# A change to a kernel

A Trainium2 kernel in raw Bass. Each change is traced through the code before it is run; then its result is given, and at the end why.

## The inputs

From the reference program:

~~~python
kernel_name = 'mk_recurrent_d2_jaxref_r8_6fe09d'
~~~

The reference program's inputs, by name, type and shape:

~~~text
L0_attn_x: float32 [2, 512, 256]
L0_attn_norm_scale: float32 [256]
L0_attn_in_proj_w: float32 [256, 1284]
L0_attn_conv_weight: float32 [4, 512]
L0_attn_conv_bias: float32 [512]
L0_attn_A_log: float32 [4]
L0_attn_dt_bias: float32 [4]
L0_attn_D: float32 [512]
L0_attn_out_proj_w: float32 [512, 256]
L0_ffn_gate_w: float32 [8, 256]
L0_ffn_fc1_w: float32 [8, 704, 256]
L0_ffn_fc2_w: float32 [8, 704, 256]
L0_ffn_proj_w: float32 [8, 256, 704]
L1_attn_Wq: float32 [2048, 256]
L1_attn_Wk: float32 [512, 256]
L1_attn_Wv: float32 [512, 256]
L1_attn_Wo: float32 [256, 2048]
L1_ffn_gamma: float32 [256]
L1_ffn_beta: float32 [256]
L1_ffn_weight: float32 [256, 256]
L1_ffn_bias: float32 [256]
L1_ffn_alpha: float32 [256]
~~~

## The kernel

This version passes the check below. Parts that the changes do not touch are left out, as marked.

~~~python
import concourse.bass as bass
from concourse import mybir
from contextlib import ExitStack
F32 = mybir.dt.float32
F32R = mybir.dt.float32r
BF16 = mybir.dt.bfloat16
U32 = mybir.dt.uint32
P = 128
BATCH, SEQ, C = 2, 512, 256
T = BATCH * SEQ
NT = T // P
TB = SEQ // P
KC = C // P
HALF = SEQ
DI, NH = 512, 4
NCH = DI // P
PROJ = 2 * DI + NH + 2 * P
DT0 = 2 * DI
B0, C0 = DT0 + NH, DT0 + NH + P
TAPS = 4
E, I = 8, 704
FULL = I // P
TAIL = I - FULL * P
NTAIL = E * TAIL // P
WM = 3 * C
FC2, PJ = C, 2 * C
H, KVH, HD = 32, 8, 64
GQ = H // KVH
GW = GQ * HD + 2 * HD
NR = GQ + 1
PAIRS = BATCH * GQ // 2
NCOL = P * TB * (TB + 1) // 2
PARAMS = {}
# ... lines 34 to 38 left out
NPARAM = _at
NCONST = 3 * P + E
NCOMB = E + NTAIL
MASKED = -1e30
PROJS = [("ssm", m) for m in range(NCH)] + [("B", 0), ("C", 0)] + [("gate", m) for m in range(NCH)]
POFF = [P * j * (j + 1) // 2 for j in range(TB)]
SCORES = [[(0, 3, 0)], [(0, 2, 0), (0, 0, 3 * P)], [(0, 1, 0), (1, 1, 2 * P)], [(1, 3, 0)], [(1, 2, 0), (1, 0, 3 * P)]]
MASKS = [(3 * P, 3 * P), (2 * P, 2 * P), (P, 0), (3 * P, 3 * P), (2 * P, 2 * P)]
HEADS_AT = (3, 5)
TURNED = [[(0, 0, 0)], [(0, 1, 0), (0, 3, 3 * P)], [(1, 0, 0)], [(1, 1, 0), (1, 3, 3 * P)], [(0, 2, 0), (1, 2, 2 * P)]]
STEPS = 5 * PAIRS
LAG = 6
TO_V = 2
# ... lines 52 to 71 left out
PREP = []
for _late, _op, _i, _k in schedule(False, False, False, True):
    PREP += [(_op, _i, _k)] + ([("F", _i, 0)] if _op == "Q" and _i < 6 else [])
TAKEN_EARLY = sum(z[0] == "X" for z in PREP)
LATE_W = sum(z[1] == "W" for z in schedule(True, False, False, False))
def layered_kernel(nc, x, params, consts, select, rope, w_in, w_out, w_moe, w_moe_tail, w_qkv, w_o, w_sign, out):
    ALU = mybir.AluOpType
    ACT = mybir.ActivationFunctionType
    AX = mybir.AxisListType
    ctx = ExitStack()
    with ctx:
        def sem(name):
            return ctx.enter_context(nc.semaphore(name))
        def sb(name, shape, dt=F32, scope=ctx):
            return scope.enter_context(nc.sbuf_tensor(name, shape, dt))
        bank = [ctx.enter_context(nc.psum_tensor(f"bank{i}", [P, HALF], F32)) for i in range(8)]
        cst = sb("cst", [P, NCONST])
        ident, upto, after = cst[:, 0:P], cst[:, P:2 * P], cst[:, 2 * P:3 * P]
# ... lines 90 to 99 left out
        sv = sb("sv", [P, 10, NT])
        def col(name, i=0):
            return par[:, PARAMS[name][0] + i:PARAMS[name][0] + i + 1]
        def cols(name):
            return par[:, PARAMS[name][0]:PARAMS[name][0] + PARAMS[name][1]]
        s1 = ExitStack()
        w_in_sb = sb("w_in_sb", [P, KC, PROJ], F32, s1)
        w_in_hi = sb("w_in_hi", [P, KC, PROJ], F32R, s1)
        w_in_lo = sb("w_in_lo", [P, KC, PROJ], F32R, s1)
        w_out_sb = sb("w_out_sb", [P, NCH, C], F32, s1)
        w_out_hi = sb("w_out_hi", [P, NCH, C], F32R, s1)
        w_out_lo = sb("w_out_lo", [P, NCH, C], F32R, s1)
        xs = sb("xs", [P, NCH, T], F32, s1)
        norm_tok = xs[:, :, :].rearrange("p a (b c) -> p (a b) c", c=C)
        xn_tok, h_tok = norm_tok[:, 0:NT, :], norm_tok[:, NT:2 * NT, :]
# ... lines 115 to 119 left out
        gate = sb("gate", [P, NCH, T], F32, s1)
        BT = sb("BT", [P, T], F32, s1)
        CT = sb("CT", [P, T], F32, s1)
        dtB = sb("dtB", [P, NT, NH + P], F32, s1)
        dts = sb("dts", [P, 8, NT, NH], F32, s1)
        a_neg = sb("a_neg", [P, NH], F32, s1)
        decay_in = sb("decay_in", [P, NH, P], F32, s1)
        within = sb("within", [P, NH, P], F32, s1)
        since = sb("since", [P, NH, P], F32, s1)
        cbm = sb("cbm", [P, P], F32, s1)
        mix = sb("mix", [P, NH, P], F32, s1)
        c_dec = sb("c_dec", [P, NH, P], F32, s1)
        x_t = sb("x_t", [P, NH, P], F32, s1)
        x_dt = sb("x_dt", [P, NH, P], F32, s1)
        x_end = sb("x_end", [P, NH, P], F32, s1)
        w_end = sb("w_end", [P, NH], F32, s1)
        state = sb("state", [P, NH, P], F32, s1)
        dx = sb("dx", [P, NCH, P], F32, s1)
        s1.close()
        s2 = ExitStack()
        sel = sb("sel", [2 * E, NCOMB * P], F32, s2)
        sel_r = sb("sel_r", [2 * E, NCOMB * P], F32R, s2)
        wraw = sb("wraw", [P, FULL, WM], F32, s2)
        w_hi = sb("w_hi", [P, FULL, WM], F32R, s2)
# ... lines 144 to 165 left out
        before = prob[:, :, :, :].rearrange("p s h n -> p (s h n)")
# ... lines 167 to 220 left out
        ssm_in, conv_start, conv_done, xs_ready = sem("ssm_in"), sem("conv_start"), sem("conv_done"), sem("xs_ready")
# ... lines 222 to 224 left out
        decay_full, cb_full, xt_full = sem("decay_full"), sem("cb_full"), sem("xt_full")
        exps_ready = sem("exps_ready")
        xt_ready, mix_ready, cdec_ready, xend_ready, cbm_ready = (sem(n) for n in ("xt_ready", "mix_ready", "cdec_ready", "xend_ready", "cbm_ready"))
        y_full, state_full, state_dec, state_ready, dx_ready, y_ready = (sem(n) for n in ("y_full", "state_full", "state_dec", "state_ready", "dx_ready", "y_ready"))
# ... lines 229 to 237 left out
        stat_ready, aggr_ready, pad_ready, az_ready, z_ready, u_ready, lg_ready, xdt_ready = (sem(n) for n in (
            "stat_ready", "aggr_ready", "pad_ready", "az_ready", "z_ready", "u_ready", "lg_ready", "xdt_ready"))
# ... lines 240 to 250 left out
        def end_phase(eng):
            k = ends[eng.engine] = ends.get(eng.engine, 0) + 1
            eng.drain().then_inc(phase_done, 1)
            eng.wait_ge(phase_done, 5 * k)
        def stepper(eng, signal):
            n = [0]
            def then(ins):
                n[0] += 1
                ins.then_inc(signal, 1)
                eng.wait_ge(signal, n[0])
            return then
        vec = nc.vector
        TT, TS, STT = vec.tensor_tensor, vec.tensor_scalar, vec.scalar_tensor_tensor
        pool = nc.gpsimd
        mm = nc.tensor.matmul
        block = ctx.enter_context(nc.Block())
        @block.sync
        def _(sp):
            xv = x.rearrange("(t p) c -> p t c", p=P)
            sp.dma_start(x_tok[:, 0:TB, :], xv[:, 0:TB, :]).then_inc(x_in[0], 16)
            sp.dma_start(x_tok[:, TB:NT, :], xv[:, TB:NT, :]).then_inc(x_in[1], 16)
            sp.dma_start(cst[:, :], consts).then_inc(cst_in, 16)
            sp.dma_start(par[:, :], params).then_inc(par_in, 16)
            sp.dma_start(w_in_sb[:, :, :], w_in).then_inc(w_in_in, 16)
            sp.dma_start(w_out_sb[:, :, :], w_out).then_inc(w_out_in, 16)
            end_phase(sp)
            sp.dma_start(sel[:, :], select).then_inc(sel_in, 16)
            for i in range(FULL):
                sp.dma_start(wraw[:, i, :], w_moe[i, :, :]).then_inc(slot_in[i], 16)
            wv = w_moe.rearrange("(e i) p n -> e i p n", i=FULL)
            with sp.Fori(0, E - 1) as e:
                for i in range(FULL):
                    sp.wait_ge(wlo_done, e * FULL + (i + 1))
                    sp.dma_start(wraw[:, i, :], wv[bass.ds(e + 1, 1), i, :, :].rearrange("a p n -> (a p) n")).then_inc(slot_in[i], 16)
            for i in range(NTAIL):
                sp.wait_ge(wlo_done, (E - 1) * FULL + i + 1)
                sp.dma_start(wraw[:, i, :], w_moe_tail[i, :, :]).then_inc(slot_in[i], 16)
            end_phase(sp)
            sp.dma_start(wsg[:, :, :], w_sign).then_inc(wsg_in, 16)
            sp.dma_start(qkv_raw[:, :, :], w_qkv[0, :, :, :]).then_inc(qkv_in, 16)
            sp.dma_start(rp[:, :, :, :], rope).then_inc(rope_in, 16)
            sp.dma_start(wo_raw[:, :, :], w_o[0, :, :, :]).then_inc(wo_in, 16)
            with sp.Fori(0, KVH - 1) as g:
                sp.wait_ge(qkvlo_done, g + 1)
                sp.dma_start(qkv_raw[:, :, :], w_qkv[bass.ds(g + 1, 1), :, :, :].rearrange("a p k n -> (a p) k n")).then_inc(qkv_in, 16)
                sp.wait_ge(wolo_done, g + 1)
                sp.dma_start(wo_raw[:, :, :], w_o[bass.ds(g + 1, 1), :, :, :].rearrange("a p k n -> (a p) k n")).then_inc(wo_in, 16)
            sp.wait_ge(x_ready, 2 * NT // 2)
            sp.dma_start(out.rearrange("(t p) c -> p t c", p=P), x_tok[:, :, :]).then_inc(out_done, 16)
            sp.wait_ge(out_done, 16)
        @block.vector
        def _(dve):
            then = stepper(dve, vstep)
            def norm_stats(src, ready=None):
                for t in range(NT):
                    if ready:
                        ready(t)
                    ins = vec.bn_stats(stats[:, t, :], src[:, t, :])
                    ins.then_inc(stat_ready, 1)
                dve.wait_ge(stat_ready, NT * norms[0] + NT)
                for t in range(NT):
                    ins = vec.bn_aggr(mv[:, t, :], stats[:, t, :])
                    ins.then_inc(aggr_ready, 1)
                dve.wait_ge(aggr_ready, NT * norms[0] + NT)
                norms[0] += 1
            norms = [0]
            roots = [0]
            def rsqrt_asked(src, eps):
                TS(root_arg, src, eps, None, ALU.add).then_inc(var_ready, 1)
            def rsqrt_made(dst):
                roots[0] += 1
                dve.wait_ge(root_ready, roots[0])
                then(vec.reciprocal(dst, root))
                then(TT(sv[:, 3, :], root_arg, dst, ALU.mult))
                then(TT(sv[:, 3, :], sv[:, 3, :], dst, ALU.mult))
                then(TS(sv[:, 3, :], sv[:, 3, :], -0.5, 1.5, ALU.mult, ALU.add))
                then(TT(dst, dst, sv[:, 3, :], ALU.mult))
            def rsqrt(dst, src, eps):
                rsqrt_asked(src, eps)
                rsqrt_made(dst)
# ... lines 331 to 352 left out
            for t in range(NT):
                dve.wait_ge(dtb_full, t + 1)
                vec.tensor_copy(dtB[:, t, :], bank[t % 2][:, 0:NH + P]).then_inc(dtb_taken, 1)
            dve.wait_ge(dtb_taken, NT)
            dve.wait_ge(par_in, 16)
# ... lines 358 to 363 left out
            then(TS(u, z, 1.0, None, ALU.add))
            TS(d, u, -1.0, None, ALU.add).then_inc(u_ready, 1)
            dve.wait_ge(lg_ready, 1)
            dve.wait_ge(u_ready, 1)
# ... lines 368 to 376 left out
            then(TS(a_neg[:, :], a_neg[:, :], -1.0, None, ALU.mult))
            TT(la, dt, a_neg[:, :].unsqueeze(1).to_broadcast([P, NT, NH]), ALU.mult).then_inc(dt_ready, 1)
            for b in range(BATCH):
                for m in range(NCH):
# ... lines 381 to 385 left out
                    for j in range(TAPS - 1):
# ... lines 387 to 389 left out
                        dve.wait_ge(conv_done, (TAPS - 1) * n + j + 1)
            def lower_y(c):
                ts = slice(c * P, (c + 1) * P)
                dve.wait_ge(y_hi_done, c + 1)
                TT(y_lo[:, :, ts], gate[:, :, ts], y_hi[:, :, ts].bitcast(F32), ALU.subtract).then_inc(y_lo_done, 1)
            def residual(b):
                cs = slice(b * HALF, (b + 1) * HALF)
                for m in range(KC):
                    dve.wait_ge(s_full, b * KC + m + 1)
                    TT(sT[:, m, cs], bank[6 + m][:, :], xnT[:, m, cs], ALU.add).then_inc(s_part, 1)
            for c in range(NT):
                ts = slice(c * P, (c + 1) * P)
                dve.wait_ge(cb_full, c + 1)
                if c:
                    dve.wait_ge(mix_ready, c)
                TT(cbm[:, :], bank[2][:, 0:P], upto, ALU.mult).then_inc(cbm_ready, 1)
                dve.wait_ge(exps_ready, c + 1)
                dve.wait_ge(dt_ready, 1)
                if c:
                    dve.wait_ge(state_full, c)
                then(TT(w_end[:, :], dt[:, c, :], within[:, :, P - 1], ALU.mult))
                dve.wait_ge(xt_full, c + 1)
                xt = bank[3][:, :].rearrange("p (h q) -> p h q", h=NH)
                TT(x_dt[:, :, :], xt, dt[:, c, :].unsqueeze(2).to_broadcast([P, NH, P]), ALU.mult).then_inc(xdt_ready, 1)
                TT(x_end[:, :, :], xt, w_end[:, :].unsqueeze(2).to_broadcast([P, NH, P]), ALU.mult).then_inc(xend_ready, 1)
                dve.wait_ge(y_full, c + 1)
                dve.wait_ge(dx_ready, c + 1)
                yv = bank[4][:, :].rearrange("p (h q) -> p h q", h=NH)
                then(TT(dx[:, :, :], yv, dx[:, :, :], ALU.add))
                TT(gate[:, :, ts], dx[:, :, :], gate[:, :, ts], ALU.mult).then_inc(y_ready, 1)
                dve.wait_ge(state_full, c + 1)
                sv_ = bank[5][:, :].rearrange("p (h q) -> p h q", h=NH)
                if c % TB == 0:
                    vec.tensor_copy(state[:, :, :], sv_).then_inc(state_ready, 1)
                else:
                    dve.wait_ge(state_dec, c - c // TB)
                    TT(state[:, :, :], state[:, :, :], sv_, ALU.add).then_inc(state_ready, 1)
                if c:
                    lower_y(c - 1)
                if c == TB:
                    residual(0)
            lower_y(NT - 1)
            residual(1)
            end_phase(dve)
            vec.memset(zero_b[:, :], 0.0).then_inc(zero_ready, 1)
            dve.wait_ge(route_full, 1)
            then(vec.tensor_copy(route[:, :, :], bank[0][:, 0:NT * E].rearrange("p (t e) -> p t e", e=E)))
            for t in range(NT):
                vec.max(top[:, t, :], route[:, t, :]).then_inc(top_ready, 1)
            dve.wait_ge(top_ready, NT)
            for t in range(NT):
                vec.max_index(topi[:, t, :], top[:, t, :], route[:, t, :]).then_inc(topi_ready, 1)
            dve.wait_ge(topi_ready, NT)
            TT(pr[:, 0, :], top[:, :, 1], top[:, :, 0], ALU.subtract).then_inc(diff_ready, 1)
# ... lines 444 to 458 left out
            for n in range(1, 2 * NCOMB, 2):
                dve.wait_ge(spread_full, n + 1)
                vec.tensor_copy(comb[:, n // 2, HALF:T], bank[n % 4][:, :]).then_inc(spread_v, 1)
            def expert(e, chunks):
                for i in range(chunks):
                    for s in range(2):
                        u = e * (2 * FULL) + (2 * i + s)
                        dve.wait_ge(ab_full, u + 1)
                        dve.wait_ge(weighted, u + 1)
                        TT(act_h[:, s, :], act_c[:, s, :], bank[2 + s][:, :], ALU.mult).then_inc(h_made, 1)
                        dve.wait_ge(hhi_done, u + 1)
                        TT(h_lo[:, s, :], act_h[:, s, :], h_hi[:, s, :].bitcast(F32), ALU.subtract).then_inc(hlo_done, 1)
# ... lines 471 to 581 left out
        def _(act):
            actv = nc.scalar.activation
            def root(n):
                act.wait_ge(var_ready, n + 1)
                actv(sv[:, 2, :], sv[:, 0, :], ACT.Sqrt).then_inc(root_ready, 1)
# ... lines 587 to 590 left out
            for k in range(2 * KC * BATCH):
# ... lines 592 to 594 left out
                if k < KC * BATCH:
                    actv(xnT[:, c, cs], bank[k][:, :], ACT.Copy)
                    actv(xnT_hi[:, c, cs], bank[k][:, :], ACT.Copy).then_inc(hi_done, 1)
                else:
                    actv(hT[:, c, cs], bank[k][:, :], ACT.Copy, scale=col("norm_scale", c))
                    actv(hT_hi[:, c, cs], bank[k][:, :], ACT.Copy, scale=col("norm_scale", c)).then_inc(hi_done, 1)
            act.wait_ge(w_in_in, 16)
            actv(w_in_hi[:, :, :], w_in_sb[:, :, :], ACT.Copy).then_inc(w_in_hi_done, 1)
            actv(a_neg[:, :], cols("A_log"), ACT.Exp).then_inc(astep, 1)
            act.wait_ge(az_ready, 1)
            actv(dts[:, 2, :, :], dts[:, 1, :, :], ACT.Exp).then_inc(z_ready, 1)
            act.wait_ge(u_ready, 1)
            actv(dts[:, 5, :, :], dts[:, 3, :, :], ACT.Ln).then_inc(lg_ready, 1)
            act.wait_ge(w_out_in, 16)
            actv(w_out_hi[:, :, :], w_out_sb[:, :, :], ACT.Copy).then_inc(w_out_hi_done, 1)
            n = 0
            for b in range(BATCH):
                cs = slice(b * HALF, (b + 1) * HALF)
                for kind, m in PROJS:
                    bk = bank[2 + n % 6]
                    act.wait_ge(pr_full, n + 1)
                    if kind == "ssm":
                        if b:
                            act.wait_ge(conv_done, (TAPS - 1) * (m + 1))
                        actv(ssm[:, m, TAPS - 1:TAPS - 1 + SEQ], bk[:, :], ACT.Copy).then_inc(ssm_in, 1)
                        actv(xs[:, m, cs], bk[:, :], ACT.Identity, scale=col("conv_w", m * TAPS + TAPS - 1),
                             bias=col("conv_b", m)).then_inc(conv_start, 1)
                    elif kind == "B":
                        actv(BT[:, cs], bk[:, :], ACT.Copy).then_inc(pr_taken, 1)
                    elif kind == "C":
                        actv(CT[:, cs], bk[:, :], ACT.Copy).then_inc(pr_taken, 1)
                    else:
                        actv(gate[:, m, cs], bk[:, :], ACT.Silu).then_inc(pr_taken, 1)
                    n += 1
                for m in range(NCH):
                    act.wait_ge(conv_done, (TAPS - 1) * (b * NCH + m + 1))
                    actv(xs[:, m, cs], xs[:, m, cs], ACT.Silu).then_inc(xs_ready, 1)
            def upper_y(c):
                ts = slice(c * P, (c + 1) * P)
                act.wait_ge(y_ready, c + 1)
                actv(y_hi[:, :, ts], gate[:, :, ts], ACT.Copy).then_inc(y_hi_done, 1)
            for c in range(NT):
                act.wait_ge(decay_full, c + 1)
                if c:
                    act.wait_ge(mix_ready, c)
                    act.wait_ge(xend_ready, c)
                actv(within[:, :, :], bank[0][:, :].rearrange("p (h q) -> p h q", h=NH), ACT.Exp)
                if c:
                    act.wait_ge(cdec_ready, c)
                    if c // TB or c % TB > 1:
                        act.wait_ge(state_dec, (c - 1) - (c - 1) // TB)
                actv(since[:, :, :], bank[1][:, :].rearrange("p (h q) -> p h q", h=NH), ACT.Exp).then_inc(exps_ready, 1)
                if c:
                    upper_y(c - 1)
            upper_y(NT - 1)
            end_phase(act)
            act.wait_ge(sel_in, 16)
            actv(sel_r[:, :], sel[:, :], ACT.Copy).then_inc(sel_ready, 1)
            act.wait_ge(diff_ready, 1)
            actv(pr[:, 1, :], pr[:, 0, :], ACT.Exp).then_inc(e2_ready, 1)
            for s in range(2):
                act.wait_ge(combt_full, s + 1)
                actv(combT[:, s * HALF:(s + 1) * HALF], bank[1 + s][0:2 * E, :], ACT.Copy).then_inc(combt_ready, 1)
            def split_hi(slot, n, arrived):
                act.wait_ge(slot_in[slot], arrived)
                act.wait_ge(hslot_free, n * 2 + 2)
                actv(w_hi[:, slot, :], wraw[:, slot, :], ACT.Copy).then_inc(whi_done, 1)
            split_hi(0, 0, 16)
            for n in range(0, 2 * NCOMB, 2):
                act.wait_ge(spread_full, n + 1)
                actv(comb[:, n // 2, 0:HALF], bank[n % 4][:, :], ACT.Copy).then_inc(spread_a, 1)
            split_hi(1, 1, 16)
            def expert(e, chunks, tail_next):
                for i in range(chunks):
                    for s in range(2):
                        u = e * (2 * FULL) + (2 * i + s)
                        act.wait_ge(ab_full, u + 1)
                        actv(act_s[:, s, :], bank[s][:, :], ACT.Silu).then_inc(silu_done, 1)
                        if s == 0 and (i + 2 < chunks or tail_next):
                            j = i + 2
                            split_hi(j % FULL, e * FULL + j, (e + (1 + j // FULL)) * 16)
                        act.wait_ge(h_made, u + 1)
                        act.wait_ge(hslot_free, u + (2 * FULL - 1))
                        actv(h_hi[:, s, :], act_h[:, s, :], ACT.Copy).then_inc(hhi_done, 1)
            with act.Fori(0, E) as e:
                expert(e, FULL, True)
# ... lines 681 to 686 left out
            for j in (0, 2, 3):
                actv(id_b[:, j * P:(j + 1) * P], ident, ACT.Copy)
            actv(id_b[:, P:2 * P], ident, ACT.Copy, scale=0.0).then_inc(mask_ready, 1)
            actv(mask_b[:, :], after, ACT.Copy, scale=MASKED).then_inc(mask_ready, 1)
            actv(id_r[:, :], ident, ACT.Copy).then_inc(mask_ready, 1)
            root(2)
            act.wait_ge(qkv_in, 16)
            actv(qkv_hi[:, :, :], qkv_raw[:, :, :], ACT.Copy).then_inc(qkvhi_done, 1)
            for k in range(KC * BATCH):
                b, c = k // KC, k % KC
# ... lines 697 to 721 left out
            def weights_q(g):
                act.wait_ge(qkv_in, g * 16 + 16)
                if not isinstance(g, int) or g:
                    act.wait_ge(qkv_full, g * NT)
                actv(qkv_hi[:, :, :], qkv_raw[:, :, :], ACT.Copy).then_inc(qkvhi_done, 1)
            def prep_copy(g, a, t, qk_bank):
                tt = g * NT + t
                act.wait_ge(qkv_full, tt + 1)
                if t == 0 and not (isinstance(g, int) and g <= 1):
                    act.wait_ge(av_done, (g - 1) * STEPS + (4 - STEPS // 2))
                if t == TB and not (isinstance(g, int) and g <= 1):
                    act.wait_ge(av_done, (g - 1) * STEPS + 4)
                actv(v_hi[:, a, t, HD:2 * HD], qk_bank[:, NR * HD:GW], ACT.Copy).then_inc(qk_copied, 1)
            def prep_hi(g, t):
                tt = g * NT + t
                act.wait_ge(rope_done, tt + 1)
                if not isinstance(tt, int) or tt > 1:
                    act.wait_ge(tq_full, tt * 2 - 2)
                actv(qk_hl[:, t % 2, 0:NR, 0, :], qkr[:, t % 2, :, :], ACT.Copy)
                actv(qk_hl[:, t % 2, NR, 0, :], qkr[:, t % 2, GQ, :], ACT.Copy).then_inc(qkhi_done, 1)
            def prep_take(g, a, t, k, turn_bank):
                tt = g * NT + t
                act.wait_ge(tq_full, tt * 2 + (1 + k))
                dst = qT[:, a, :, t * P:(t + 1) * P] if k == 0 else kT[:, a, :, t * P:(t + 1) * P]
                n = GQ if k == 0 else 2
                actv(dst, turn_bank[:, 0:n * P].rearrange("p (h n) -> p h n", n=P), ACT.Copy,
                     scale=1.0 if k == 0 else HD ** -0.5).then_inc(tq_taken, 1)
            def attend(now, now_set, steps):
                for late, op, i, k in steps:
# ... lines 751 to 762 left out
                    elif op == "T":
                        b_ = (i + k) % 4
                        act.wait_ge(pt_full, u + 1)
                        act.wait_ge(av_done, u + 1)
                        actv(p_hi[:, b_, :], bank[2 + b_ % 2][:, :], ACT.Copy).then_inc(phi_done, 1)
                    elif op == "O":
                        b, m = i // 2, i % 2
                        act.wait_ge(av_done, q * 5 + 9)
                        if m == 0 and not (isinstance(g, int) and b * KC + g * (BATCH * KC) <= 1):
                            act.wait_ge(wo_full, g * (BATCH * KC) + (b * KC - 1))
                        actv(o_hi[:, b, m, :], bank[4 + m][:, :], ACT.Copy).then_inc(ohi_done, 1)
                    elif op == "VO":
                        act.wait_ge(wo_in, g * 16 + 16)
                        act.wait_ge(wo_full, g * (BATCH * KC) + 1)
                        actv(wo_hi[:, :, :], wo_raw[:, :, :], ACT.Copy).then_inc(wohi_done, 1)
                    elif op == "VQ":
                        weights_q(g + 1)
# ... lines 780 to 803 left out
        def _(gp_):
            GT = pool.tensor_tensor
            gp_.wait_ge(w_in_hi_done, 1)
            GT(w_in_lo[:, :, :], w_in_sb[:, :, :], w_in_hi[:, :, :].bitcast(F32), ALU.subtract).then_inc(w_in_ready, 1)
            gp_.wait_ge(w_out_hi_done, 1)
            GT(w_out_lo[:, :, :], w_out_sb[:, :, :], w_out_hi[:, :, :].bitcast(F32), ALU.subtract).then_inc(w_out_ready, 1)
            gp_.wait_ge(dt_ready, 1)
            def decay(c):
                if c:
                    gp_.wait_ge(decay_full, c)
                GT(decay_in[:, :, :], upto.unsqueeze(1).to_broadcast([P, NH, P]),
                   dts[:, 7, c, :].unsqueeze(2).to_broadcast([P, NH, P]), ALU.mult).then_inc(decay_ready, 1)
            decay(0)
            for c in range(NT):
                b = c // TB
                ts = slice(c * P, (c + 1) * P)
                gp_.wait_ge(xs_ready, (b + 1) * NCH)
                if c:
                    gp_.wait_ge(y_ready, c)
                GT(dx[:, :, :], xs[:, :, ts], cols("D").unsqueeze(2).to_broadcast([P, NCH, P]), ALU.mult).then_inc(dx_ready, 1)
                gp_.wait_ge(exps_ready, c + 1)
                gp_.wait_ge(cbm_ready, c + 1)
                if c:
                    gp_.wait_ge(y_full, c)
                GT(mix[:, :, :], within[:, :, :], cbm[:, :].unsqueeze(1).to_broadcast([P, NH, P]), ALU.mult).then_inc(mix_ready, 1)
                if c + 1 < NT and not c % TB:
                    decay(c + 1)
                if c % TB:
                    GT(c_dec[:, :, :], since[:, :, :], CT[:, ts].unsqueeze(1).to_broadcast([P, NH, P]), ALU.mult).then_inc(cdec_ready, 1)
                    if c + 1 < NT:
                        decay(c + 1)
                    gp_.wait_ge(y_full, c + 1)
                    gp_.wait_ge(state_ready, c)
                    GT(state[:, :, :], state[:, :, :], since[:, :, P - 1].unsqueeze(2).to_broadcast([P, NH, P]), ALU.mult).then_inc(state_dec, 1)
                else:
                    gp_.sem_inc(cdec_ready, 1)
            end_phase(gp_)
            def split_lo(slot, n):
                gp_.wait_ge(whi_done, n + 1)
                GT(w_lo[:, slot, :], wraw[:, slot, :], w_hi[:, slot, :].bitcast(F32), ALU.subtract).then_inc(wlo_done, 1)
            split_lo(0, 0)
            split_lo(1, 1)
            gp_.wait_ge(spread_a, NCOMB)
            gp_.wait_ge(spread_v, NCOMB)
            def expert(e, chunks, tail_next):
                for i in range(chunks):
                    which = bass.ds(e, 1) if chunks == FULL else slice(E + i, E + i + 1)
                    for s in range(2):
                        u = e * (2 * FULL) + (2 * i + s)
                        gp_.wait_ge(silu_done, u + 1)
                        gp_.sem_inc(silu_seen, 1)
                        GT(act_c[:, s, :], act_s[:, s, :], comb[:, which, s * HALF:(s + 1) * HALF].rearrange("p a n -> p (a n)"),
                           ALU.mult).then_inc(weighted, 1)
                        if s == 0 and (i + 2 < chunks or tail_next):
                            split_lo((i + 2) % FULL, e * FULL + (i + 2))
# ... lines 859 to 867 left out
            def weights_q(g):
                gp_.wait_ge(qkvhi_done, g + 1)
                GT(qkv_lo[:, :, :], qkv_raw[:, :, :], qkv_hi[:, :, :].bitcast(F32), ALU.subtract).then_inc(qkvlo_done, 1)
            def prep_rope(g, t):
                tt = g * NT + t
                gp_.wait_ge(turned, tt + 1)
                GT(qkr[:, t % 2, :, :], qkr[:, t % 2, :, :], rot[:, t % 2, :, :], ALU.add).then_inc(rope_done, 1)
            def prep_lo(g, t):
                tt = g * NT + t
                gp_.wait_ge(qkhi_done, tt + 1)
                GT(qk_hl[:, t % 2, 0:NR, 1, :], qkr[:, t % 2, :, :], qk_hl[:, t % 2, 0:NR, 0, :].bitcast(F32),
                   ALU.subtract).then_inc(qklo_done, 1)
# ... lines 880 to 911 left out
        def _(pe):
            def tr(dst, src):
                return nc.tensor.transpose(dst, src, ident)
            def split3(dst, w_h, w_l, m_h, m_l, start, stop):
                mm(dst, w_l, m_h, start=start, stop=False)
                mm(dst, w_h, m_l, start=False, stop=False)
                return mm(dst, w_h, m_h, start=False, stop=stop)
# ... lines 919 to 953 left out
            def out_product(b):
                cs = slice(b * HALF, (b + 1) * HALF)
                pe.wait_ge(w_out_ready, 1)
                pe.wait_ge(y_lo_done, (b + 1) * TB)
                for m in range(KC):
                    if b:
                        pe.wait_ge(s_part, m + 1)
                    for k in range(NCH):
                        ins = split3(bank[6 + m][:, :], w_out_hi[:, k, m * P:(m + 1) * P], w_out_lo[:, k, m * P:(m + 1) * P],
                                     y_hi[:, k, cs], y_lo[:, k, cs], k == 0, k == NCH - 1)
                    ins.then_inc(s_full, 1)
            pe.wait_ge(ones_ready, 1)
            pe.wait_ge(pr_taken, BATCH * (NCH + 2))
            pe.wait_ge(conv_start, BATCH * NCH)
            for c in range(NT):
                b = c // TB
                ts = slice(c * P, (c + 1) * P)
                pe.wait_ge(decay_ready, c + 1)
                if c:
                    pe.wait_ge(exps_ready, c)
                else:
                    pe.wait_ge(dtb_taken, NT)
                dec = decay_in[:, :, :].rearrange("p h q -> p (h q)")
                mm(bank[0][:, :], after, dec, start=True, stop=True)
                mm(bank[1][:, :], ones[:, :], dec, start=True, stop=True).then_inc(decay_full, 1)
                if c:
                    pe.wait_ge(cbm_ready, c)
                mm(bank[2][:, 0:P], BT[:, ts], CT[:, ts], start=True, stop=True).then_inc(cb_full, 1)
                pe.wait_ge(xs_ready, (b + 1) * NCH)
                if c:
                    pe.wait_ge(xend_ready, c)
                for h in range(NH):
                    ins = tr(bank[3][:, h * P:(h + 1) * P], xs[:, h, ts])
                ins.then_inc(xt_full, 1)
                pe.wait_ge(mix_ready, c + 1)
                pe.wait_ge(xdt_ready, c + 1)
                if c % TB:
                    pe.wait_ge(cdec_ready, c + 1)
                if c:
                    pe.wait_ge(state_ready, c)
                    pe.wait_ge(y_ready, c)
                for h in range(NH):
                    dst = bank[4][:, h * P:(h + 1) * P]
                    ins = mm(dst, x_dt[:, h, :], mix[:, h, :], start=True, stop=c % TB == 0)
                    if c % TB:
                        ins = mm(dst, state[:, h, :], c_dec[:, h, :], start=False, stop=True)
                ins.then_inc(y_full, 1)
                pe.wait_ge(xend_ready, c + 1)
                mm(bank[5][:, :], dtB[:, c, NH:NH + P], x_end[:, :, :].rearrange("p h q -> p (h q)"),
                   start=True, stop=True).then_inc(state_full, 1)
                if c == TB:
                    out_product(0)
            out_product(1)
            end_phase(pe)
            pe.sem_inc(hslot_free, 2 * FULL)
            for t in range(NT):
                for c in range(KC):
# ... lines 1011 to 1023 left out
            for n in range(2 * NCOMB):
                k, s = n // 2, n % 2
                if n >= 4:
                    pe.wait_ge(spread_a if n % 2 == 0 else spread_v, (n - 4) // 2 + 1)
                mm(bank[n % 4][:, :], sel_r[:, k * P:(k + 1) * P], combT[:, s * HALF:(s + 1) * HALF],
                   start=True, stop=True).then_inc(spread_full, 1)
            pe.wait_ge(spread_a, NCOMB)
            pe.wait_ge(spread_v, NCOMB)
            def in_products(slot, s):
                cs = slice(s * HALF, (s + 1) * HALF)
                for bk, at in ((bank[s], 0), (bank[2 + s], FC2)):
                    for c in range(KC):
                        w = slice(at + c * P, at + (c + 1) * P)
                        ins = split3(bk[:, :], w_hi[:, slot, w], w_lo[:, slot, w], xnT_hi[:, c, cs], xnT_lo[:, c, cs],
                                     c == 0, c == KC - 1)
                ins.then_inc(ab_full, 1)
# ... lines 1040 to 1067 left out
            def turn_norm(k, src, ready, bk):
                b, c = k // KC, k % KC
                pe.wait_ge(ready, NT + (b + 1) * TB)
                for t in range(TB):
                    ins = tr(bk[:, t * P:(t + 1) * P], src[:, b * TB + t, c * P:(c + 1) * P])
                ins.then_inc(tr_full, 1)
# ... lines 1074 to 1100 left out
            def prep_qkv(g, t, event, qk_bank):
                if t == 0:
                    pe.wait_ge(qkvlo_done, g + 1)
                if not isinstance(event, int) or event > 0:
                    pe.wait_ge(b6_free, event)
                for c in range(KC):
                    ts = slice(t * P, (t + 1) * P)
                    ins = split3(qk_bank[:, 0:GW], xnT_hi[:, c, ts], xnT_lo[:, c, ts], qkv_hi[:, c, :], qkv_lo[:, c, :],
                                 c == 0, c == KC - 1)
                ins.then_inc(qkv_full, 1)
            def prep_turn(g, t, k, ahead, turn_bank):
                tt = g * NT + t
                if k == 0:
                    pe.wait_ge(qklo_done, tt + 1)
                if not isinstance(tt, int) or tt * 2 + k > ahead:
                    pe.wait_ge(tq_taken, tt * 2 + (k - ahead))
                flat = qk_hl[:, t % 2, :, :, :].rearrange("p h a d -> p (h a d)")
                for j in range(GQ if k == 0 else 2):
                    at = j * P if k == 0 else GQ * P + j * HD
                    ins = mm(turn_bank[:, j * P:(j + 1) * P], flat[:, at:at + P], id_r[:, :], start=True, stop=True)
                ins.then_inc(tq_full, 1)
# ... lines 1122 to 1214 left out
    upto = p[:, None] <= p[None, :]
    after = p[:, None] > p[None, :]
# ... lines 1217 to 1230 left out
def kernel(**inputs):
# ... lines 1232 to 1235 left out
    def by_column(v):
        return v.reshape(-1, P).T
    def rows(v):
        return np.broadcast_to(v, (P, v.shape[0]))
# ... lines 1240 to 1249 left out
    def chunks(f, n):
        return f.reshape(n, P, KC, P).transpose(0, 3, 2, 1).reshape(n, P, C)
# ... lines 1252 to 1267 left out
    args = [nc.dram_tensor(k, v.shape, mybir.dt.from_np(v.dtype), kind="ExternalInput").ap() for k, v in sent.items()]
    args.append(nc.dram_tensor("out_x", (T, C), F32, kind="ExternalOutput").ap())
# ... lines 1270 to 1273 left out
~~~

## The check

Each version is built for the chip and then run in the instruction-level simulator with its race detector on. The run must end, and the outputs must be finite and agree with the reference within bounds. A version can fail by a data race, a semaphore race, a deadlock, NaN or inf, wrong values, a read of memory that it has not written, or a refusal by the build. The simulator fills memory that was never written with NaN and refuses most reads of bytes that still belong to an earlier tile.

## Change 1, to the kernel above

~~~diff
--- before.py
+++ after.py
@@ -103,9 +103,6 @@
         def cols(name):
             return par[:, PARAMS[name][0]:PARAMS[name][0] + PARAMS[name][1]]
         s1 = ExitStack()
-        w_in_sb = sb("w_in_sb", [P, KC, PROJ], F32, s1)
-        w_in_hi = sb("w_in_hi", [P, KC, PROJ], F32R, s1)
-        w_in_lo = sb("w_in_lo", [P, KC, PROJ], F32R, s1)
         w_out_sb = sb("w_out_sb", [P, NCH, C], F32, s1)
         w_out_hi = sb("w_out_hi", [P, NCH, C], F32R, s1)
         w_out_lo = sb("w_out_lo", [P, NCH, C], F32R, s1)
@@ -123,18 +120,24 @@
         dtB = sb("dtB", [P, NT, NH + P], F32, s1)
         dts = sb("dts", [P, 8, NT, NH], F32, s1)
         a_neg = sb("a_neg", [P, NH], F32, s1)
-        decay_in = sb("decay_in", [P, NH, P], F32, s1)
-        within = sb("within", [P, NH, P], F32, s1)
-        since = sb("since", [P, NH, P], F32, s1)
-        cbm = sb("cbm", [P, P], F32, s1)
-        mix = sb("mix", [P, NH, P], F32, s1)
-        c_dec = sb("c_dec", [P, NH, P], F32, s1)
-        x_t = sb("x_t", [P, NH, P], F32, s1)
-        x_dt = sb("x_dt", [P, NH, P], F32, s1)
-        x_end = sb("x_end", [P, NH, P], F32, s1)
-        w_end = sb("w_end", [P, NH], F32, s1)
+        decay_in = sb("decay_in", [P, 2, NH, P], F32, s1)
+        w_end = sb("w_end", [P, 2, NH], F32, s1)
+        dx = sb("dx", [P, 2, NCH, P], F32, s1)
         state = sb("state", [P, NH, P], F32, s1)
-        dx = sb("dx", [P, NCH, P], F32, s1)
+        s1_in = ExitStack()
+        w_in_sb = sb("w_in_sb", [P, KC, PROJ], F32, s1_in)
+        w_in_hi = sb("w_in_hi", [P, KC, PROJ], F32R, s1_in)
+        w_in_lo = sb("w_in_lo", [P, KC, PROJ], F32R, s1_in)
+        s1_in.close()
+        s1_scan = ExitStack()
+        within = sb("within", [P, 2, NH, P], F32, s1_scan)
+        since = sb("since", [P, 2, NH, P], F32, s1_scan)
+        cbm = sb("cbm", [P, 2, P], F32, s1_scan)
+        mix = sb("mix", [P, 2, NH, P], F32, s1_scan)
+        c_dec = sb("c_dec", [P, 2, NH, P], F32, s1_scan)
+        x_dt = sb("x_dt", [P, 2, NH, P], F32, s1_scan)
+        x_end = sb("x_end", [P, 2, NH, P], F32, s1_scan)
+        s1_scan.close()
         s1.close()
         s2 = ExitStack()
         sel = sb("sel", [2 * E, NCOMB * P], F32, s2)
@@ -397,36 +400,42 @@
                 for m in range(KC):
                     dve.wait_ge(s_full, b * KC + m + 1)
                     TT(sT[:, m, cs], bank[6 + m][:, :], xnT[:, m, cs], ALU.add).then_inc(s_part, 1)
-            for c in range(NT):
-                ts = slice(c * P, (c + 1) * P)
+            def scan_front(c):
                 dve.wait_ge(cb_full, c + 1)
-                if c:
-                    dve.wait_ge(mix_ready, c)
-                TT(cbm[:, :], bank[2][:, 0:P], upto, ALU.mult).then_inc(cbm_ready, 1)
+                if c > 1:
+                    dve.wait_ge(mix_ready, c - 1)
+                TT(cbm[:, c % 2, :], bank[2][:, 0:P], upto, ALU.mult).then_inc(cbm_ready, 1)
                 dve.wait_ge(exps_ready, c + 1)
                 dve.wait_ge(dt_ready, 1)
-                if c:
-                    dve.wait_ge(state_full, c)
-                then(TT(w_end[:, :], dt[:, c, :], within[:, :, P - 1], ALU.mult))
+                if c > 1:
+                    dve.wait_ge(state_full, c - 1)
+                then(TT(w_end[:, c % 2, :], dt[:, c, :], within[:, c % 2, :, P - 1], ALU.mult))
                 dve.wait_ge(xt_full, c + 1)
                 xt = bank[3][:, :].rearrange("p (h q) -> p h q", h=NH)
-                TT(x_dt[:, :, :], xt, dt[:, c, :].unsqueeze(2).to_broadcast([P, NH, P]), ALU.mult).then_inc(xdt_ready, 1)
-                TT(x_end[:, :, :], xt, w_end[:, :].unsqueeze(2).to_broadcast([P, NH, P]), ALU.mult).then_inc(xend_ready, 1)
+                TT(x_dt[:, c % 2, :, :], xt, dt[:, c, :].unsqueeze(2).to_broadcast([P, NH, P]), ALU.mult).then_inc(xdt_ready, 1)
+                TT(x_end[:, c % 2, :, :], xt, w_end[:, c % 2, :].unsqueeze(2).to_broadcast([P, NH, P]), ALU.mult).then_inc(xend_ready, 1)
+            def scan_back(c):
+                ts = slice(c * P, (c + 1) * P)
+                yv, added = (bank[i][:, :].rearrange("p (h q) -> p h q", h=NH) for i in (4, 5))
                 dve.wait_ge(y_full, c + 1)
+                if c % TB:
+                    then(TT(state[:, :, :], state[:, :, :], since[:, c % 2, :, P - 1].unsqueeze(2).to_broadcast([P, NH, P]), ALU.mult))
+                dve.wait_ge(state_full, c + 1)
+                if c % TB:
+                    TT(state[:, :, :], state[:, :, :], added, ALU.add).then_inc(state_ready, 1)
+                else:
+                    vec.tensor_copy(state[:, :, :], added).then_inc(state_ready, 1)
                 dve.wait_ge(dx_ready, c + 1)
-                yv = bank[4][:, :].rearrange("p (h q) -> p h q", h=NH)
-                then(TT(dx[:, :, :], yv, dx[:, :, :], ALU.add))
-                TT(gate[:, :, ts], dx[:, :, :], gate[:, :, ts], ALU.mult).then_inc(y_ready, 1)
-                dve.wait_ge(state_full, c + 1)
-                sv_ = bank[5][:, :].rearrange("p (h q) -> p h q", h=NH)
-                if c % TB == 0:
-                    vec.tensor_copy(state[:, :, :], sv_).then_inc(state_ready, 1)
-                else:
-                    dve.wait_ge(state_dec, c - c // TB)
-                    TT(state[:, :, :], state[:, :, :], sv_, ALU.add).then_inc(state_ready, 1)
-                if c:
-                    lower_y(c - 1)
-                if c == TB:
+                then(TT(dx[:, c % 2, :, :], yv, dx[:, c % 2, :, :], ALU.add))
+                TT(gate[:, :, ts], dx[:, c % 2, :, :], gate[:, :, ts], ALU.mult).then_inc(y_ready, 1)
+            for c in range(NT + 1):
+                if c < NT:
+                    scan_front(c)
+                if c > 0:
+                    scan_back(c - 1)
+                if c > 1:
+                    lower_y(c - 2)
+                if c == TB + 3:
                     residual(0)
             lower_y(NT - 1)
             residual(1)
@@ -633,19 +642,24 @@
                 ts = slice(c * P, (c + 1) * P)
                 act.wait_ge(y_ready, c + 1)
                 actv(y_hi[:, :, ts], gate[:, :, ts], ACT.Copy).then_inc(y_hi_done, 1)
-            for c in range(NT):
-                act.wait_ge(decay_full, c + 1)
-                if c:
-                    act.wait_ge(mix_ready, c)
-                    act.wait_ge(xend_ready, c)
-                actv(within[:, :, :], bank[0][:, :].rearrange("p (h q) -> p h q", h=NH), ACT.Exp)
-                if c:
-                    act.wait_ge(cdec_ready, c)
-                    if c // TB or c % TB > 1:
-                        act.wait_ge(state_dec, (c - 1) - (c - 1) // TB)
-                actv(since[:, :, :], bank[1][:, :].rearrange("p (h q) -> p h q", h=NH), ACT.Exp).then_inc(exps_ready, 1)
-                if c:
-                    upper_y(c - 1)
+            for c in range(NT + 1):
+                if c < NT:
+                    act.wait_ge(decay_full, c + 1)
+                    if c > 1:
+                        act.wait_ge(mix_ready, c - 1)
+                        act.wait_ge(cdec_ready, c - 1)
+                        act.wait_ge(xend_ready, c - 1)
+                        act.wait_ge(state_ready, c - 1)
+                    actv(within[:, c % 2, :, :], bank[0][:, :].rearrange("p (h q) -> p h q", h=NH), ACT.Exp)
+                    actv(since[:, c % 2, :, :], bank[1][:, :].rearrange("p (h q) -> p h q", h=NH), ACT.Exp).then_inc(exps_ready, 1)
+                    act.wait_ge(xs_ready, (c // TB + 1) * NCH)
+                    if c > 1:
+                        act.wait_ge(y_ready, c - 1)
+                    for h in range(NCH):
+                        ins = actv(dx[:, c % 2, h, :], xs[:, h, c * P:(c + 1) * P], ACT.Copy, scale=col("D", h))
+                    ins.then_inc(dx_ready, 1)
+                if c > 1:
+                    upper_y(c - 2)
             upper_y(NT - 1)
             end_phase(act)
             act.wait_ge(sel_in, 16)
@@ -809,32 +823,24 @@
             GT(w_out_lo[:, :, :], w_out_sb[:, :, :], w_out_hi[:, :, :].bitcast(F32), ALU.subtract).then_inc(w_out_ready, 1)
             gp_.wait_ge(dt_ready, 1)
             def decay(c):
-                if c:
-                    gp_.wait_ge(decay_full, c)
-                GT(decay_in[:, :, :], upto.unsqueeze(1).to_broadcast([P, NH, P]),
+                if c > 1:
+                    gp_.wait_ge(decay_full, c - 1)
+                GT(decay_in[:, c % 2, :, :], upto.unsqueeze(1).to_broadcast([P, NH, P]),
                    dts[:, 7, c, :].unsqueeze(2).to_broadcast([P, NH, P]), ALU.mult).then_inc(decay_ready, 1)
             decay(0)
             for c in range(NT):
-                b = c // TB
                 ts = slice(c * P, (c + 1) * P)
-                gp_.wait_ge(xs_ready, (b + 1) * NCH)
-                if c:
-                    gp_.wait_ge(y_ready, c)
-                GT(dx[:, :, :], xs[:, :, ts], cols("D").unsqueeze(2).to_broadcast([P, NCH, P]), ALU.mult).then_inc(dx_ready, 1)
+                if c + 1 < NT:
+                    decay(c + 1)
                 gp_.wait_ge(exps_ready, c + 1)
                 gp_.wait_ge(cbm_ready, c + 1)
-                if c:
-                    gp_.wait_ge(y_full, c)
-                GT(mix[:, :, :], within[:, :, :], cbm[:, :].unsqueeze(1).to_broadcast([P, NH, P]), ALU.mult).then_inc(mix_ready, 1)
-                if c + 1 < NT and not c % TB:
-                    decay(c + 1)
+                if c > 1:
+                    gp_.wait_ge(y_full, c - 1)
+                GT(mix[:, c % 2, :, :], within[:, c % 2, :, :], cbm[:, c % 2, :].unsqueeze(1).to_broadcast([P, NH, P]),
+                   ALU.mult).then_inc(mix_ready, 1)
                 if c % TB:
-                    GT(c_dec[:, :, :], since[:, :, :], CT[:, ts].unsqueeze(1).to_broadcast([P, NH, P]), ALU.mult).then_inc(cdec_ready, 1)
-                    if c + 1 < NT:
-                        decay(c + 1)
-                    gp_.wait_ge(y_full, c + 1)
-                    gp_.wait_ge(state_ready, c)
-                    GT(state[:, :, :], state[:, :, :], since[:, :, P - 1].unsqueeze(2).to_broadcast([P, NH, P]), ALU.mult).then_inc(state_dec, 1)
+                    GT(c_dec[:, c % 2, :, :], since[:, c % 2, :, :], CT[:, ts].unsqueeze(1).to_broadcast([P, NH, P]),
+                       ALU.mult).then_inc(cdec_ready, 1)
                 else:
                     gp_.sem_inc(cdec_ready, 1)
             end_phase(gp_)
@@ -965,43 +971,47 @@
             pe.wait_ge(ones_ready, 1)
             pe.wait_ge(pr_taken, BATCH * (NCH + 2))
             pe.wait_ge(conv_start, BATCH * NCH)
-            for c in range(NT):
-                b = c // TB
+            def scan_front(c):
                 ts = slice(c * P, (c + 1) * P)
                 pe.wait_ge(decay_ready, c + 1)
                 if c:
                     pe.wait_ge(exps_ready, c)
                 else:
                     pe.wait_ge(dtb_taken, NT)
-                dec = decay_in[:, :, :].rearrange("p h q -> p (h q)")
+                dec = decay_in[:, c % 2, :, :].rearrange("p h q -> p (h q)")
                 mm(bank[0][:, :], after, dec, start=True, stop=True)
                 mm(bank[1][:, :], ones[:, :], dec, start=True, stop=True).then_inc(decay_full, 1)
                 if c:
                     pe.wait_ge(cbm_ready, c)
                 mm(bank[2][:, 0:P], BT[:, ts], CT[:, ts], start=True, stop=True).then_inc(cb_full, 1)
-                pe.wait_ge(xs_ready, (b + 1) * NCH)
+                pe.wait_ge(xs_ready, (c // TB + 1) * NCH)
                 if c:
                     pe.wait_ge(xend_ready, c)
                 for h in range(NH):
                     ins = tr(bank[3][:, h * P:(h + 1) * P], xs[:, h, ts])
                 ins.then_inc(xt_full, 1)
+            def scan_back(c):
                 pe.wait_ge(mix_ready, c + 1)
                 pe.wait_ge(xdt_ready, c + 1)
-                if c % TB:
-                    pe.wait_ge(cdec_ready, c + 1)
+                pe.wait_ge(cdec_ready, c + 1)
                 if c:
                     pe.wait_ge(state_ready, c)
                     pe.wait_ge(y_ready, c)
                 for h in range(NH):
                     dst = bank[4][:, h * P:(h + 1) * P]
-                    ins = mm(dst, x_dt[:, h, :], mix[:, h, :], start=True, stop=c % TB == 0)
+                    ins = mm(dst, x_dt[:, c % 2, h, :], mix[:, c % 2, h, :], start=True, stop=c % TB == 0)
                     if c % TB:
-                        ins = mm(dst, state[:, h, :], c_dec[:, h, :], start=False, stop=True)
+                        ins = mm(dst, state[:, h, :], c_dec[:, c % 2, h, :], start=False, stop=True)
                 ins.then_inc(y_full, 1)
                 pe.wait_ge(xend_ready, c + 1)
-                mm(bank[5][:, :], dtB[:, c, NH:NH + P], x_end[:, :, :].rearrange("p h q -> p (h q)"),
+                mm(bank[5][:, :], dtB[:, c, NH:NH + P], x_end[:, c % 2, :, :].rearrange("p h q -> p (h q)"),
                    start=True, stop=True).then_inc(state_full, 1)
-                if c == TB:
+            for c in range(NT + 1):
+                if c < NT:
+                    scan_front(c)
+                if c > 0:
+                    scan_back(c - 1)
+                if c == TB + 2:
                     out_product(0)
             out_product(1)
             end_phase(pe)
~~~

### Trace

1. The diff, in order.
 - Allocation: `w_in_*` moves to scope `s1_in`, which closes before `s1_scan` opens. `within, since, cbm, mix, c_dec, x_dt, x_end` get two slots in `s1_scan`. `decay_in, w_end, dx` get two slots in `s1`. `x_t` goes.
 - DVE: the loop splits into `scan_front(c)` and `scan_back(c-1)`. The state decay moves here from Pool. `lower_y` lags two, and `residual(0)` comes at `c == TB + 3`.
 - ACT: its waits become c-1, it makes `dx`, and `upper_y` lags two.
 - Pool: `dx` and the state decay go, and `decay(c + 1)` moves to the head of the trip.
 - PE: front/back split, `cdec_ready` waited on every trip, `out_product(0)` at `c == TB + 2`.

2. Space. `PROJ` = 1024+4+256 = 1284, so each `w_in` tensor takes 2·1284·4 = 10272 bytes and three take 30816. The scan scope holds six tensors of 4096 plus `cbm` at 1024, or 25600, less than the space freed. The permanent additions are smaller than what left `s1`, so the peak of `s1` falls. No printed line uses `x_t`.

3. Overlay. Can a scan tensor overwrite `w_in_*` while a projection reads it? Before the first matmul of `scan_front(0)` PE waits `pr_taken` for B, C and gate, `conv_start` for all ssm products, and `dtb_taken, NT` for the dt products. Each is raised by a reader of a finished projection.
 - ACT writes `within[0]` after `decay_full` 1, DVE writes `cbm` after `cb_full` 1 and `x_dt` after `xt_full` 1, and Pool writes `mix` after `exps_ready` 1. All follow that PE point.
 - Pool's early `decay(0)` and `decay(1)` write `decay_in`, which lies in `s1` and does not overlay `w_in`.
 - The DMA into `w_in_sb` and the two split passes precede the projections. The overlay is ordered.

4. DVE front, slot c%2. At c=2, `cbm[0]` waits `mix_ready` 1, so mix(0) has read it. `w_end[0]`, `x_dt[0]` and `x_end[0]` follow `state_full` 1, raised by the bank 5 matmul. The y products of trip 0 precede it, and the Trainium skill's TensorE page says matmuls start and complete in program order. At c=7 the values are 6 and 6, again the last user of slot 1, trip 5. The `then` on `w_end` closes its same-engine read.

5. DVE back. At c=1, `y_full` 2 means PE has read `state` for trip 1, and that PE pass had waited `state_ready` 1, so the previous write is complete too. The decay is stepped by `then`, and the addition waits `state_full` 2. At c=4 `tensor_copy` overwrites `state` after `y_full` 5, behind PE's `state_ready` 4. `since[c%2]` was covered by `exps_ready` c+1 in the front. Each TT has at most one PSUM input (bank 4 or 5). Closed.

6. ACT. At c=2 `within[0]` needs mix(0) and w_end(0) finished: `mix_ready` 1 and `xend_ready` 1 (x_end follows the completed w_end). `since[0]` needs c_dec(0), absent, and the state decay of trip 0, absent; at c=3, `cdec_ready` 2 and `state_ready` 2 cover trip 1.
 - `dx[c%2]`: the gate product of c-2 is its last reader, covered by `y_ready` c-1. `xs` is ready by `xs_ready` 4 or 8.
 - `ACT.Copy` with a column `scale` is the form already applied to `hT`. Only the fourth `dx` activation increments; the ACT queue is strict FIFO, and DVE waits c+1.

7. Pool slots. `decay(c+1)` waits `decay_full` c, so the matmuls of c-1 have left that slot; `decay(1)` takes an unused slot. `mix` and `c_dec` at c wait `y_full` c-1, the last reader of their slot. Reads of `within`, `since` and `cbm` follow `exps_ready` c+1 and `cbm_ready` c+1.

8. PE banks. Banks 0 and 1 wait `exps_ready` c, bank 2 `cbm_ready` c, bank 3 `xend_ready` c (x_dt comes before x_end on DVE), bank 4 `y_ready` c, bank 5 `state_ready` c. Front(c+1) now runs before back(c), on banks 0–3 against 4–5, so no bank is shared. In bank 4 each head's start and accumulate pair is finished before the next head starts.

9. Deadlock? The PE order is F0 F1 B0 F2 B1 … F7 B6 B7, and DVE's is the same. ACT trip 2 needs `state_ready` 1 and `y_ready` 1, from DVE B0, which precedes DVE F2. DVE B0 needs PE B0, after PE F1, which needs only ACT trip 0, DVE F0 and Pool's `decay(1)`.
 - Middle: PE at c=6 runs F6, B5, then `out_product(0)`, needing `y_lo_done` 4, made by `lower_y(3)` at DVE c=5. That needs `upper_y(3)`, at ACT c=5.
 - `residual(0)` at DVE c=7 takes `s_full` 1 and 2 from it.
 - End: ACT c=8 gives `upper_y(6)`, then 7. DVE gives `lower_y(6)`, then 7 before `residual(1)`; `out_product(1)` finds `s_part` 1 and 2. No cycle.

10. `cdec_ready`. Trip 0 raises it to 1 by `gp_.sem_inc`, trips 1–3 by the products, trip 4 by `sem_inc` again. Can trip 4's increment overtake c_dec(3)? Formerly Pool waited `y_full, c + 1` after every `c_dec`, so c_dec(3) was complete. That wait left with the state block.
 - Now Pool after c_dec(3) issues decay(5), waits `exps_ready` 5, `cbm_ready` 5 and `y_full` 3, issues mix(4), then increments. `exps_ready` 5 rests on `cdec_ready` 3, not 4. PE B3, waiting 4, comes after F4.
 - The Trainium skill's PSUM page says a sequencer-only semaphore operation waits for prior instructions to be dispatched, not completed. On that reading the fourth count could come from the `sem_inc`, and B3 could read `c_dec[1]` too early; ACT trip 5 also waits 4.

11. Weight of that. Between c_dec(3) and the increment lie two further Pool products and a wait on trip 4's exponentials, so an in-order run yields the fourth count from c_dec(3). Both increments stand on one Pool stream, and each core starts its next instruction only when its share of the last is done. The printed lines do not show whether this `sem_inc` retires behind the two products or is counted at dispatch. The doubt stays open.

12. Weighing. Slots, banks, the overlay and progress all close. The riskiest new access is the read of `c_dec[:, 1]` in B3, closed by `pe.wait_ge(cdec_ready, c + 1)` if Pool's increments keep stream order; otherwise it is a semaphore race. The balance leans slightly to a pass.

Verdict before the run: it passes the check (chance of passing: 56 in 100).

### Result

The version failed with a semaphore race.

~~~text
SemaphoreRace: Pool (I-3512) increments semaphore 154:cdec_ready from 4 to 5 and is not ordered after PE (I-4415)'s wait for it >= 4, which can be met by Pool (I-3505) (incremented it to 4) and also by this update: on hardware the wait may pass after either.
~~~

## Trying a fix

Step 10 found this race: Pool (I-3512) is trip 4's `sem_inc`, I-3505 is c_dec(3), and PE's wait for 4 is B3's. Waiting for Pool's own fourth count before that `sem_inc` restores the order that the removed `y_full, c + 1` wait supplied.

~~~diff
--- before.py
+++ after.py
@@ -843,4 +843,6 @@
                        ALU.mult).then_inc(cdec_ready, 1)
                 else:
+                    if c:
+                        gp_.wait_ge(cdec_ready, c)
                     gp_.sem_inc(cdec_ready, 1)
             end_phase(gp_)
~~~

At trip 4 `sem_inc` now follows the increments to 4, so only completed products can meet PE's wait or ACT's for that count. Four increments precede it on Pool, and c_dec(3) needs nothing later, so no deadlock arises; counts and space are unchanged. Trip 5's product follows `sem_inc` as trip 1's does. The remaining risk is a fault in trips 5 to 7 or the shifted output products, whose slots and banks close on recount. Chance of passing: 88 in 100.

The patched version passed the check.

The run confirms that one added wait clears the message and that no fault shows behind it; no chip ran it. It cures the fault and keeps the change whole, but Pool's stream must now wait for c_dec(3) before going on.

Two corrections. "restores the order": the removed wait put the `sem_inc` after PE's wait, and so after c_dec(3)'s increment too; the new one puts it only after that increment, which is enough. "only completed products": trip 0's `sem_inc` gives one of the four counts.

## Why change 1 failed

An increment that a wait for at least a count did not count is safe when it is ordered after that wait or after the increments counted; the message denies the first, and the code lacked the second. Before, `y_full` 4 came after PE's wait, and Pool waited for it in trip 3. By the Trainium skill's PSUM page a chip could be harmed too: PE could read `c_dec` early (not run).

The trace in hindsight. Step 10 reached the exact pair and the lost wait, and step 11 talked it down. It leaned on two Pool products lying between and on each core starting its next instruction after its share of the last. That orders compute work on the cores and says nothing of an increment made by the sequencer.

Step 11 also left open whether the `sem_inc` is counted at dispatch, though the PSUM page cited in step 10 answers it. What remained was whether any wait ahead of the `sem_inc` depends on c_dec(3) or on B3's wait. Of `decay_full` 4 inside `decay(5)`, `exps_ready` 5, `cbm_ready` 5 and `y_full` 3, none does. Step 12 therefore set a found fault against an assumed stream order.

To carry over. When a change removes a wait, check each increment that a wait for at least a count does not count but that can meet it in place of a counted one: it must still be ordered after that wait or after the increments which that wait counts. Stream order alone does not put a `sem_inc` after the increment of an earlier engine instruction, since the sequencer's increment does not wait for earlier instructions to complete.
